# A change to a kernel

A Trainium2 kernel in raw Bass. Each change is traced through the code before it is run; then its result is given, and at the end why.

## The inputs

From the reference program:

~~~python
kernel_name = 'mk_lm_tower_d4_tok_ids512_r4_36b264'
~~~

The reference program's inputs, by name, type and shape:

~~~text
x: int32 [32, 128]
L0_tok_w: float32 [50257, 128]
L0_attn_ln1_w: float32 [4, 128]
L0_attn_ln1_b: float32 [4, 128]
L0_attn_ln2_w: float32 [4, 128]
L0_attn_ln2_b: float32 [4, 128]
L0_attn_s4_log_A_real: float32 [4, 2, 128, 32]
L0_attn_s4_A_imag: float32 [4, 2, 128, 32]
L0_attn_s4_C_re: float32 [4, 2, 128, 32]
L0_attn_s4_C_im: float32 [4, 2, 128, 32]
L0_attn_s4_log_dt: float32 [4, 2, 128]
L0_attn_s4_D: float32 [4, 2, 128]
L0_attn_s4_out_w: float32 [4, 2, 256, 128]
L0_attn_s4_out_b: float32 [4, 2, 256]
L0_attn_ff_w1: float32 [4, 1024, 128]
L0_attn_ff_b1: float32 [4, 1024]
L0_attn_ff_w2: float32 [4, 128, 512]
L0_attn_ff_b2: float32 [4, 128]
L0_ffn_ln1_g: float32 [128]
L0_ffn_ln1_b: float32 [128]
L0_ffn_wq: float32 [128, 128]
L0_ffn_wk: float32 [128, 128]
L0_ffn_wv: float32 [128, 128]
L0_ffn_wo: float32 [128, 128]
L0_ffn_ln2_g: float32 [128]
L0_ffn_ln2_b: float32 [128]
L0_ffn_wr: float32 [128, 64]
L0_ffn_w1: float32 [64, 128, 512]
L0_ffn_b1: float32 [64, 512]
L0_ffn_w2: float32 [64, 512, 128]
L0_ffn_b2: float32 [64, 128]
L1_attn_Wqkv: float32 [384, 128]
L1_attn_gamma: float32 [384]
L1_attn_beta: float32 [384]
L1_attn_Wproj: float32 [128, 128]
L1_attn_bproj: float32 [128]
L1_ffn_ln1_g: float32 [128]
L1_ffn_ln1_b: float32 [128]
L1_ffn_Wq: float32 [128, 128]
L1_ffn_bq: float32 [128]
L1_ffn_Wk: float32 [128, 128]
L1_ffn_bk: float32 [128]
L1_ffn_Wv: float32 [128, 128]
L1_ffn_bv: float32 [128]
L1_ffn_Wo: float32 [128, 128]
L1_ffn_bo: float32 [128]
L1_ffn_gate_W: float32 [128, 8]
L1_ffn_gate_b: float32 [8]
L1_ffn_W1: float32 [8, 128, 512]
L1_ffn_b1: float32 [8, 512]
L1_ffn_W2: float32 [8, 512, 128]
L1_ffn_b2: float32 [8, 128]
L2_attn_w_qkv: float32 [128, 384]
L2_attn_b_qkv: float32 [384]
L2_attn_w_out: float32 [128, 128]
L2_attn_b_out: float32 [128]
L2_ffn_Wg: float32 [128, 8]
L2_ffn_W1: float32 [8, 128, 128]
L2_ffn_b1: float32 [8, 128]
L2_ffn_W2: float32 [8, 128, 128]
L2_ffn_b2: float32 [8, 128]
L2_ffn_gamma: float32 [8, 128]
L2_ffn_beta: float32 [8, 128]
L3_attn_wq: float32 [128, 128]
L3_attn_bq: float32 [128]
L3_attn_wk: float32 [128, 128]
L3_attn_bk: float32 [128]
L3_attn_wv: float32 [128, 128]
L3_attn_bv: float32 [128]
L3_attn_wg: float32 [128, 128]
L3_attn_bg: float32 [128]
L3_ffn_gate_w: float32 [16, 128]
L3_ffn_re_w1: float32 [16, 128, 512]
L3_ffn_re_b1: float32 [16, 512]
L3_ffn_re_w2: float32 [16, 512, 128]
L3_ffn_re_b2: float32 [16, 128]
L3_ffn_se_w1: float32 [2, 128, 512]
L3_ffn_se_b1: float32 [2, 512]
L3_ffn_se_w2: float32 [2, 512, 128]
L3_ffn_se_b2: float32 [2, 128]
~~~

## The kernel

This version passes the check below. Parts that the changes do not touch are left out, as marked.

~~~python
from contextlib import ExitStack
import numpy as np
import concourse.bass as bass
from concourse import mybir
F32 = mybir.dt.float32
BF16 = mybir.dt.bfloat16
I32 = mybir.dt.int32
U32 = mybir.dt.uint32
ALU = mybir.AluOpType
ACT = mybir.ActivationFunctionType
AX_X = mybir.AxisListType.X
P = 128
B = 32
G = 4
NCH = B // G
W = G * P
# ... lines 17 to 41 left out
        sb = lambda name, shape, dt=F32: ctx.enter_context(nc.sbuf_tensor(name, shape, dt))
        self.h = sb("h", [P, B, P])
        self.x = sb("x", [P, B, P])
        self.ident = sb("ident", [P, P])
# ... lines 46 to 51 left out
    for rows, width in ((core.slots_in, P + 1), (core.returned, P)):
# ... lines 53 to 55 left out
class Stage:
# ... lines 57 to 66 left out
    def sb(self, name, shape, dt=F32):
        return self.ctx.enter_context(self.nc.sbuf_tensor(f"{self.name}_{name}", shape, dt))
    def ps(self, name, shape, dt=F32):
        return self.ctx.enter_context(self.nc.psum_tensor(f"{self.name}_{name}", shape, dt))
    def sem(self, name):
        self.sems.append(self.nc.alloc_semaphore(f"{self.name}_{name}"))
        return self.sems[-1]
def chunk(t, c):
    return t[:, bass.ds(c * G, G), :]
def flat(ap):
    return ap.rearrange("p a b -> p (a b)")
# ... lines 78 to 83 left out
            def _(sp):
                with nc.allow_non_contiguous_dma("token ids, one column per sequence"):
                    sp.dma_start(ids[:, :], ins["x"].rearrange("b s -> s b")).then_inc(ids_in, 16)
                sp.dma_start(core.ident[:, :], ins["ident"]).then_inc(const_in, 16)
                sp.wait_ge(const_in, 16)
                sp.wait_ge(ids_in, 16)
            @block.gpsimd
            def _(pool):
                nc.gpsimd.memset(core.zero[:, :], 0.0)
                nc.gpsimd.memset(core.neg_half[:, :], -0.5).then_inc(const_set, 1)
                pool.wait_ge(const_set, 1)
def stage_norm(core, name, src=None, dst=None, rows=None):
    src, dst = src or core.h, dst or core.x
# ... lines 97 to 106 left out
                def _(sp):
                    for k, row in enumerate(rows):
                        sp.dma_start(gain_bias[:, k, :], core.ins[row].partition_broadcast(P)).then_inc(rows_in, 16)
# ... lines 110 to 139 left out
            def _(pool):
                pool.wait_ge(var_done, 1)
                nc.gpsimd.tensor_tensor(rs[:, :], ve[:, :], core.neg_half[:, :], ALU.pow).then_inc(rstd_done, 1)
def s4_kernels(core, kf, ids, free):
    nc, ins = core.nc, core.ins
    N = NL * NS
    with Stage(core, "s4k") as st:
# ... lines 147 to 186 left out
        with nc.Block() as block:
            @block.gpsimd
            def _(pool):
                for b in range(B):
                    nc.gpsimd.indirect_dma_start(core.h[:, b, :], None, ins["L0_tok_w"],
                                                 bass.IndirectOffsetOnAxis(ids[:, b:b + 1], 0)).then_inc(rows_in, 16)
                pool.wait_ge(rows_in, 16 * B)
                pool.wait_ge(coef_done, 1)
                for n, layer in enumerate(range(NL - POOL_LAYERS, NL)):
                    if n:
                        pool.wait_ge(reduced, n)
                    multiply(nc.gpsimd, pool_rows, layer).then_inc(pool_mul, 1)
            @block.sync
            def _(sp):
                for k, name in enumerate(("s4_log_A_real", "s4_A_imag", "s4_C_re", "s4_C_im")):
                    sp.dma_start((raw[:, k - 1, :] if k else logs[:, 0:N]).rearrange("p (l n) -> p l n", n=NS),
                                 ins["L0_attn_" + name].rearrange("i j h n -> h (i j) n")).then_inc(raw_in, 16)
                sp.dma_start(dft[:, :, :], ins["dft"]).then_inc(raw_in, 16)
                with nc.allow_non_contiguous_dma("one value per channel and layer"):
                    sp.dma_start(logs[:, N:N + NL], ins["L0_attn_s4_log_dt"].rearrange("i j h -> h (i j)")).then_inc(raw_in, 16)
                    sp.dma_start(skip[:, :], ins["L0_attn_s4_D"].rearrange("i j h -> h (i j)")).then_inc(raw_in, 16)
                sp.wait_ge(raw_in, 16 * 7)
                start_zeroing(core, sp)
            @block.scalar
            def _(act):
                act.wait_ge(arg_done, 1)
                nc.scalar.activation(flat(trig[:, :, :]), flat(red[:, :, :]), ACT.Sin).then_inc(trig_done, 1)
                for g in range(NL // G):
                    act.wait_ge(tr_done, G * (g + 1))
                    nc.scalar.copy(chunk(ker_t, g), chunk(ps_t, g)).then_inc(trc_done, 1)
                    act.wait_ge(dft_done, g + 1)
                    for m in range(3):
                        nc.scalar.copy(chunk(kf[:, m], g), ps_f[:, g, m, :].rearrange("p (l n) -> p l n", n=P)).then_inc(kf_done, 1)
                act.wait_ge(kf_done, 3 * NL // G)
            @block.vector
            def _(dve):
                steps = [0]
                def then(*made):
                    made[-1].then_inc(chain, 1)
                    steps[0] += 1
                    dve.wait_ge(chain, steps[0])
# ... lines 228 to 298 left out
                src = ang[:, :, :]
                for c in (c1, c2, c3):
                    then(nc.vector.scalar_tensor_tensor(out=red[:, :, :], in0=turns[:, :, :], scalar=-c, in1=src,
                                                        op0=ALU.mult, op1=ALU.add))
                    src = red[:, :, :]
# ... lines 304 to 368 left out
            def _(pe):
                pe.wait_ge(raw_in, 16 * 7)
                for g in range(NL // G):
                    for layer in range(G * g, G * g + G):
                        pe.wait_ge(ker_done, layer + 1)
                        nc.tensor.transpose(ps_t[:, layer, :], ker[:, layer, :], core.ident[:, :]).then_inc(tr_done, 1)
# ... lines 375 to 380 left out
    def __init__(self, core, st, name=""):
        self.nc, self.core = core.nc, core
# ... lines 383 to 385 left out
        self.turn = st.sb(name + "turn", [P, 1])
# ... lines 387 to 463 left out
            def _(dve):
                dve.wait_ge(weights_in, 16 * (8 + DEPTH))
                nc.vector.tensor_scalar(out_w[:, :, 0:P], out_w[:, :, 0:P], 0.5, None, ALU.mult).then_inc(halved, 1)
                nc.vector.tensor_scalar(out_b[:, :, 0:P], out_b[:, :, 0:P], 0.5, None, ALU.mult).then_inc(halved, 1)
                dve.wait_ge(halved, 2)
# ... lines 469 to 474 left out
            def _(sp):
                for d in range(DEPTH):
                    ff.load(sp, d)
            @block.tensor
            def _(pe):
                for d in range(DEPTH):
                    s4.tensor(pe, d)
                    ff.tensor(pe, d)
            @block.scalar
            def _(act):
                for d in range(DEPTH):
                    s4.scalar(act, d)
                    ff.scalar(act, d)
            @block.gpsimd
            def _(pool):
                for d in range(DEPTH):
                    s4.gpsimd(pool, d)
                    ff.gpsimd(pool, d)
            @block.vector
            def _(dve):
                for d in range(DEPTH):
                    s4.vector(dve, d)
                    ff.vector(dve, d)
                dve.wait_ge(ff.res_done, NCH * DEPTH)
S4_STEPS = 2 * NCH
def late(i, n, before=0):
# ... lines 501 to 503 left out
        self.nc, self.core, self.u, self.dft, self.kf = core.nc, core, u, dft, kf
# ... lines 505 to 517 left out
        nc, base = self.nc, S4_STEPS * d
# ... lines 519 to 531 left out
        nc, base = self.nc, S4_STEPS * d
# ... lines 533 to 543 left out
        nc, base = self.nc, S4_STEPS * d
# ... lines 545 to 582 left out
        base = S4_STEPS * d
# ... lines 584 to 593 left out
        base = S4_STEPS * d
# ... lines 595 to 641 left out
        nc, base, norm = self.nc, S4_STEPS * d, self.norm
# ... lines 643 to 661 left out
        nc, base = self.nc, S4_STEPS * d
# ... lines 663 to 683 left out
class FeedForward:
    def __init__(self, core, st, u, norm_cols, b1, b2, ps_u, ps_t, ps_o):
        self.nc, self.core, self.u, self.norm_cols, self.b1, self.b2 = core.nc, core, u, norm_cols, b1, b2
# ... lines 687 to 692 left out
        self.xn = st.sb("xn", [P, 2, G, P])
        self.xt = st.sb("xt", [P, 2, W])
# ... lines 695 to 710 left out
        nc, core, base = self.nc, self.core, NCH * d
# ... lines 712 to 735 left out
    def scale(self, dve, d, i):
        base = NCH * d
        if base + i >= 2:
            dve.wait_ge(self.tr_done, base + i - 1)
        self.norm.scale(dve, self.xn[:, i % 2, :, :], chunk(self.core.x, i), base + i, i % 2).then_inc(self.normed, 1)
    def vector(self, dve, d):
        nc, core, base = self.nc, self.core, NCH * d
# ... lines 743 to 795 left out
        base = NCH * d
# ... lines 797 to 803 left out
        nc, base = self.nc, NCH * d
# ... lines 805 to 818 left out
    def transpose(self, pe, d, i):
        base = NCH * d
        pe.wait_ge(self.normed, base + i + 1)
        if base + i >= 2:
            pe.wait_ge(self.xt_done, base + i - 1)
        if i < 2:
            pe.wait_ge(self.s4.gelu_done, S4_STEPS * (d + 1) - 1 + i)
        for g in range(G):
            last = self.nc.tensor.transpose(self.ps_t[:, i % 2, P * g:P * g + P], self.xn[:, i % 2, g, :],
                                            self.core.ident[:, :])
        last.then_inc(self.tr_done, 1)
    def tensor(self, pe, d):
        nc, base = self.nc, NCH * d
# ... lines 832 to 873 left out
class Attention:
    def __init__(self, core, name, src, wq, wk, wv, softmax, scale, wo=None, bq=None, bk=None, bv=None, bo=None,
                 affine=None, wg=None, bg=None, dst=None, sums=None, norm=None):
        self.norm_to, self.norm_rows = norm or (None, ())
        self.dst, self.sums = dst, sums
        self.core, self.name, self.src = core, name, src
# ... lines 880 to 883 left out
    def run(self):
        core, nc, ins = self.core, self.core.nc, self.core.ins
        softmax, src = self.softmax, self.src
        NU = 2 * B
        with Stage(core, self.name) as st:
# ... lines 889 to 896 left out
            xt, qt, kt = (st.sb(n, [P, 2, W]) for n in ("xt", "qt", "kt"))
# ... lines 898 to 911 left out
            ps_p = st.ps("ps_p", [P, 2, 512])
# ... lines 913 to 924 left out
            with nc.Block() as block:
                @block.sync
                def _(sp):
# ... lines 928 to 932 left out
                    with nc.allow_non_contiguous_dma("one value per feature"):
                        for n in col_names:
                            sp.dma_start(col[n], ins[n].unsqueeze(1)).then_inc(sem["w_in"], 16)
                    for n in row_names:
                        sp.dma_start(row[n], ins[n].unsqueeze(0).partition_broadcast(P)).then_inc(sem["w_in"], 16)
# ... lines 938 to 941 left out
                def _(pe):
# ... lines 943 to 951 left out
                    def project_q(c):
                        pe.wait_ge(sem["xt"], c + 1)
# ... lines 954 to 959 left out
                        mm(ps_m[:, 1, :], w[self.wq][:, :], xt[:, c % 2, :], start=True, stop=True).then_inc(sem["q_mm"], 1)
                    def project_k(c):
                        mm(ps_m[:, 0, :], w[self.wk][:, :], xt[:, c % 2, :], start=True, stop=True).then_inc(sem["k_mm"], 1)
# ... lines 963 to 1052 left out
                def _(act):
                    act.wait_ge(sem["w_in"], 16 * loads)
                    def copy_xt(c):
# ... lines 1056 to 1060 left out
                        if self.affine:
                            nc.scalar.activation(xt[:, c % 2, :], ps_m[:, 0, :], ACT.Identity, bias=col[self.affine[1]],
                                                 scale=col[self.affine[0]]).then_inc(sem["xt"], 1)
                        else:
                            nc.scalar.copy(xt[:, c % 2, :], ps_m[:, 0, :]).then_inc(sem["xt"], 1)
                    def copy_q(c, what, bank, bias, to, is_stationary):
# ... lines 1067 to 1075 left out
                        else:
                            nc.scalar.copy(to[:, c % 2, :], ps_m[:, bank, :]).then_inc(sem[what], 1)
# ... lines 1078 to 1085 left out
                    def copy_pt(n):
# ... lines 1087 to 1089 left out
                        nc.scalar.copy(flat(pt[:, n % 2, :, :]), ps_p[:, n % 2, :]).then_inc(sem["pt"], 1)
                    def copy_ot(c):
# ... lines 1092 to 1094 left out
                        nc.scalar.copy(ot[:, c % 2, :], ps_m[:, 0, :]).then_inc(sem["ot"], 1)
# ... lines 1096 to 1123 left out
                def _(pool):
# ... lines 1125 to 1131 left out
                    for b in range(B):
                        c = b // G
                        if b % G == 0:
                            pool.wait_ge(sem["k" if softmax else "q"], c + 1)
                            if self.bo:
                                pool.wait_ge(sem["x_tr"], c + 1)
                                nc.gpsimd.tensor_tensor(chunk(core.x, c), chunk(core.x, c),
                                                        row[self.bo].broadcast_to((P, G, P)), ALU.add).then_inc(sem["bo"], 1)
# ... lines 1140 to 1157 left out
                def _(dve):
# ... lines 1159 to 1184 left out
                    def shift(n):
# ... lines 1186 to 1190 left out
                        tt(shifted[:, n % 2, :, :], bank4(ps_s[:, n % 2, :]),
                           mx[:, n % 2, :].unsqueeze(2).broadcast_to((P, UNIT, P)),
                           ALU.subtract).then_inc(sem["score_read"], 1)
# ... lines 1194 to 1240 left out
                    for n in range(NU + lag):
# ... lines 1242 to 1259 left out
                        if self.norm_to is not None and n < NU and c >= 2:
# ... lines 1261 to 1264 left out
                    if self.norm_to is not None:
# ... lines 1266 to 1268 left out
                    if self.norm_to is not None:
# ... lines 1270 to 1281 left out
BS = 256
BT = BS // P
C_L0 = 2 * (B * P * 2 // 64)
assert C_L0 == BS
def blocks_of(experts, k):
    return (B * P * k + experts * (BS - 1)) // BS
# ... lines 1288 to 1313 stand in the diff
        self.gates = st.sb("gates", [P, B, k])
        self.to = st.sb("to", [P, B, k], I32)
        self.tags = st.sb("tags", [P, B, k])
        self.blocks = blocks_of(experts, k)
        self.block_expert = st.sb("block_expert", [P, self.blocks], I32)
def stage_route(core, name, r, xt, x_rows, gate_w, gate_b=None, over="probs", gate="share", capacity=None,
                scatter=True):
    nc, ins, E, K = core.nc, core.ins, r.experts, r.k
    cols = B * E
    nbank = -(-cols // 512)
    width = min(cols, 512)
    with Stage(core, name) as st:
        w = st.sb("w", [P, E])
# ... lines 1327 to 1333 stand in the diff
        top, idx = st.sb("top", [P, B, 8]), st.sb("idx", [P, B, 8], U32)
# ... lines 1335 to 1349 stand in the diff
            @block.sync
            def _(sp):
                sp.dma_start(w[:, :], gate_w).then_inc(sem["in"], 16)
                sp.dma_start(iota[:, :, :], ins["iota_row"].unsqueeze(1)).then_inc(sem["in"], 16)
                sp.dma_start(tri[:, :], ins["tri"]).then_inc(sem["in"], 16)
                sp.dma_start(token[:, :], ins["token"]).then_inc(sem["in"], 16)
                if gate_b is not None:
                    sp.dma_start(bias[:, :, :], gate_b.unsqueeze(0).partition_broadcast(P)).then_inc(sem["in"], 16)
# ... lines 1358 to 1378 stand in the diff
                if gate == "softmax":
                    act.wait_ge(sem["keyed"], 1)
                    nc.scalar.activation(flat(topk[:, :, :]), flat(topm[:, :, :]), ACT.Exp).then_inc(sem["keyed_exp"], 1)
                if sc:
                    for b in range(B):
                        sc.scalar(act, b)
            @block.vector
            def _(dve):
                made = [0]
                def then(*i):
                    i[-1].then_inc(sem["chain"], 1)
                    made[0] += 1
                    dve.wait_ge(sem["chain"], made[0])
# ... lines 1392 to 1398 stand in the diff
                dve.wait_ge(sem["mm"], 1)
                got = ps_l[:, :, 0:width].rearrange("p n (b e) -> p (n b) e", e=E)
                if gate_b is not None:
                    then(tt(lg[:, :, :], got, bias[:, :, :].broadcast_to((P, B, E)), ALU.add))
                else:
                    then(nc.vector.tensor_copy(lg[:, :, :], got))
                if over == "probs":
                    then(nc.vector.tensor_reduce(mx[:, :], lg[:, :, :], AX_X, ALU.max))
                    tt(lg[:, :, :], lg[:, :, :], per_tile(mx), ALU.subtract).then_inc(sem["sub"], 1)
# ... lines 1408 to 1413 left out
                    values = lg
                for b in range(B):
                    i = nc.vector.max(top[:, b, :], values[:, b, :])
                then(i)
# ... lines 1418 to 1424 stand in the diff
                    if gate == "softmax":
                        tt(topm[:, :, :], top[:, :, 0:K], top[:, :, 0:1].broadcast_to((P, B, K)),
                           ALU.subtract).then_inc(sem["keyed"], 1)
                        dve.wait_ge(sem["keyed_exp"], 1)
                    else:
                        then(nc.vector.tensor_copy(topk[:, :, :], top[:, :, 0:K]))
# ... lines 1431 to 1454 stand in the diff
                    then(ts(nb[:, :], nb[:, :], magic, None, ALU.add))
                    then(ts(nb[:, :], nb[:, :], magic, None, ALU.subtract))
                    then(nc.vector.tensor_tensor_scan(end[:, :], nb[:, :], nb[:, :], 0.0, ALU.add, ALU.bypass))
                    then(tt(start[:, 0, :], end[:, :], nb[:, :], ALU.subtract))
                    then(ts(start[:, 0, :], start[:, 0, :], float(BS), None, ALU.mult))
                    nblk = r.blocks
                    then(tt(past[:, :, :], end[:, :].unsqueeze(1).broadcast_to((P, nblk, E)),
                            iota[:, 0, 0:nblk].unsqueeze(2).broadcast_to((P, nblk, E)), ALU.is_le))
                    then(nc.vector.tensor_reduce(which[:, :], past[:, :, :], AX_X, ALU.add))
                    then(ts(which[:, :], which[:, :], float(E - 1), None, ALU.min))
                    then(nc.vector.tensor_copy(r.block_expert[:, :], which[:, :]))
                    then(tt(pos[:, :, :], before, start[:, :, :].broadcast_to((P, B, E)), ALU.add))
                else:
                    then(nc.vector.tensor_copy(pos[:, :, :], before))
                for k in range(K):
                    then(tt(picked[:, :, :], pos[:, :, :], oh[:, k, :, :], ALU.mult))
                    then(nc.vector.tensor_reduce(posk[:, :, k], picked[:, :, :], AX_X, ALU.add))
                if capacity is None:
                    then(nc.vector.tensor_copy(r.to[:, :, :], posk[:, :, :]))
                else:
                    then(ts(drop[:, :, :], posk[:, :, :], float(capacity), None, ALU.is_ge))
                    then(ts(posk[:, :, :], posk[:, :, :], float(capacity - 1), None, ALU.min))
                    then(nc.vector.scalar_tensor_tensor(out=slot[:, :, :], in0=idxf[:, :, :], scalar=float(capacity),
                                                        in1=posk[:, :, :], op0=ALU.mult, op1=ALU.add))
                    then(ts(spare[:, :, :], slot[:, :, :], float(SLOTS), None, ALU.subtract))
                    then(tt(spare[:, :, :], spare[:, :, :], drop[:, :, :], ALU.mult))
                    then(tt(slot[:, :, :], slot[:, :, :], spare[:, :, :], ALU.subtract))
# ... lines 1482 to 1489 left out
            def _(pool):
                pool.wait_ge(sem["placed"], 1)
                if sc:
                    sc.gpsimd(pool)
class Scatter:
    STAGED = 4
    def __init__(self, core, st, r, x_rows):
        self.core, self.nc, self.r, self.x_rows = core, core.nc, r, x_rows
        self.staged = st.sb("staged", [P, self.STAGED, r.k, P + 1])
        self.copied, self.tagged = st.sem("copied"), st.sem("tagged")
# ... lines 1500 to 1503 left out
    def scalar(self, act, b):
        K = self.r.k
        self.free(act, b)
        self.nc.scalar.copy(self.staged[:, b % self.STAGED, :, 0:P],
                            self.x_rows[:, b:b + 1, :].broadcast_to((P, K, P))).then_inc(self.copied, 1)
# ... lines 1509 to 1511 left out
    def gpsimd(self, pool):
        K = self.r.k
        pool.wait_ge(self.core.zeroed, 32)
        for b in range(B):
            pool.wait_ge(self.copied, b + 1)
# ... lines 1517 to 1521 left out
        for wrote in self.wrote:
            pool.wait_ge(wrote, 16 * K * B // self.STAGED)
# ... lines 1524 to 1533 left out
def stage_experts(core, name, r, blocks, packed, rows_in, func, grouped, norm=False):
    nc, ins = core.nc, core.ins
    F = 2 * P + 1
    M = packed.shape[2] // F
    with Stage(core, name) as st:
# ... lines 1539 to 1546 left out
        xt, mid = st.sb("xt", [P, 2, BS]), st.sb("mid", [P, 2, M, BS])
# ... lines 1548 to 1562 left out
        per = 3
# ... lines 1564 to 1567 left out
        with nc.Block() as block:
# ... lines 1569 to 1586 left out
            def _(pe):
                def turn(g, k):
                    pe.wait_ge(loaded[k], 16 * per * (g // RING + 1))
                    if late(g, 2):
                        pe.wait_ge(x_t, g - 1)
                    for t in range(BT):
                        last = nc.tensor.transpose(ps_t[:, k % 2, P * t:P * t + P], xin[:, k, t, 0:P], core.ident[:, :])
                    last.then_inc(x_tr, 1)
# ... lines 1595 to 1626 left out
            def _(act):
                def copy_x(g, k):
# ... lines 1629 to 1631 left out
                    nc.scalar.copy(xt[:, k % 2, :], ps_t[:, k % 2, 0:BS]).then_inc(x_t, 1)
# ... lines 1633 to 1739 left out
def stage_combine(core, name, r, add=None, out=None):
    nc, K = core.nc, r.k
    per = G * K
    with Stage(core, name) as st:
        R = 4
        y = st.sb("y", [P, R, K, G, P])
        got = [st.sem(f"got{k}") for k in range(R)]
        added, used, normed, stored = (st.sem(n) for n in ("added", "used", "normed", "stored"))
        norm = Norm(core, st) if out is None else None
        with nc.Block() as block:
            @block.sync
            def _(sp):
                for c in range(NCH):
                    if c >= R:
                        sp.wait_ge(used, per * (c - R + 1))
                    for k in range(K):
                        rows = core.returned[(k * NCH + c) * W:(k * NCH + c) * W + W, :]
                        sp.dma_start(y[:, c % R, k, :, :], rows.rearrange("(g p) d -> p g d", p=P)).then_inc(got[c % R], 16)
            if out is not None:
                @block.scalar
                def _(act):
                    for c in range(NCH):
                        act.wait_ge(used, per * (c + 1))
                        act.dma_start(out[G * c:G * c + G].rearrange("b s d -> s b d"), chunk(core.h, c)).then_inc(stored, 16)
                    act.wait_ge(stored, 16 * NCH)
# ... lines 1765 to 1781 stand in the diff
                            dve.wait_ge(used, per * c + G * k)
                        for g in range(G):
                            b = G * c + g
                            nc.vector.scalar_tensor_tensor(out=core.h[:, b, :], in0=y[:, c % R, k, g, :],
                                                           scalar=r.gates[:, b, k:k + 1], in1=core.h[:, b, :],
                                                           op0=ALU.mult, op1=ALU.add).then_inc(used, 1)
                    if norm:
                        if c:
                            scale(c - 1)
                        dve.wait_ge(used, per * (c + 1))
                        norm.statistics(dve, chunk(core.h, c), c, c % 2)
                dve.wait_ge(used, B * K)
# ... lines 1794 to 1796 left out
def stage_l0_ffn(core, xn):
    nc, ins = core.nc, core.ins
    with Stage(core, "l0f") as st:
        Attention(core, "l0f_att", xn, "L0_ffn_wq", "L0_ffn_wk", "L0_ffn_wv", True, HD ** -0.5, wo="L0_ffn_wo",
                  affine=("L0_ffn_ln1_g", "L0_ffn_ln1_b"), norm=(xn, ("L0_ffn_ln2_g", "L0_ffn_ln2_b"))).run()
# ... lines 1802 to 1808 stand in the diff
def stage_l1_ffn(core):
    nc, ins = core.nc, core.ins
    with Stage(core, "l1f") as st:
        t = st.sb("t", [P, B, P])
        Attention(core, "l1f_att", core.x, "L1_ffn_Wq", "L1_ffn_Wk", "L1_ffn_Wv", True, HD ** -0.5, wo="L1_ffn_Wo",
                  bq="L1_ffn_bq", bk="L1_ffn_bk", bv="L1_ffn_bv", bo="L1_ffn_bo",
                  norm=(t, ("L1_ffn_ln1_g", "L1_ffn_ln1_b"))).run()
# ... lines 1816 to 1822 stand in the diff
def stage_l2_ffn(core):
    nc, ins = core.nc, core.ins
    with Stage(core, "l2f") as st:
# ... lines 1826 to 1832 stand in the diff
def stage_shared(core, name, r, xt, w1, b1, w2, b2, experts):
    nc, ins, S = core.nc, core.ins, experts
    M = w1.shape[2] // P
    with Stage(core, name) as st:
        w1s, w2s = st.sb("w1", [P, S, M * P]), st.sb("w2", [P, S, M, P])
        b1s, b2s = st.sb("b1", [P, S, M]), st.sb("b2", [P, S, P])
        mid = st.sb("mid", [P, 2, M, W])
        ps_u, ps_o = st.ps("ps_u", [P, 4, 512]), st.ps("ps_o", [P, 2, 512])
        loaded, up, acted, down, added, scaled = (st.sem(n) for n in ("loaded", "up", "acted", "down", "added", "scaled"))
        sc = Scatter(core, st, r, core.x)
        N = NCH
        with nc.Block() as block:
            @block.gpsimd
            def _(pool):
                sc.gpsimd(pool)
            @block.sync
            def _(sp):
                sp.dma_start(w1s[:, :, :], w1.rearrange("s p f -> p s f")).then_inc(loaded, 16)
                sp.dma_start(w2s[:, :, :, :], w2.rearrange("s (m p) d -> p s m d", p=P)).then_inc(loaded, 16)
                sp.dma_start(b1s[:, :, :], b1.rearrange("s p m -> p s m")).then_inc(loaded, 16)
                sp.dma_start(b2s[:, :, :], b2.partition_broadcast(P)).then_inc(loaded, 16)
                sp.wait_ge(loaded, 64)
            @block.tensor
            def _(pe):
# ... lines 1857 to 1864 left out
                def second(n):
                    c, s = n // S, n % S
                    pe.wait_ge(acted, M * (n + 1))
                    if n >= 2:
                        pe.wait_ge(added, n - 1)
# ... lines 1870 to 1893 left out
            def _(dve):
# ... lines 1895 to 1900 left out
                for c in range(NCH):
                    last = tt(chunk(core.h, c), chunk(core.h, c), b2s[:, 0:1, :].broadcast_to((P, G, P)), ALU.add)
                last.then_inc(scaled, 1)
                dve.wait_ge(scaled, 3)
                for n in range(S * N):
# ... lines 1906 to 1909 left out
                    if n:
                        dve.wait_ge(added, n)
                    nc.vector.scalar_tensor_tensor(out=chunk(core.h, c), in0=bank4(ps_o[:, n % 2, :]), scalar=1.0 / S,
                                                   in1=chunk(core.h, c), op0=ALU.mult, op1=ALU.add).then_inc(added, 1)
                dve.wait_ge(added, S * N)
def stage_l3_ffn(core, out):
    nc, ins = core.nc, core.ins
    with Stage(core, "l3f") as st:
# ... lines 1918 to 1924 stand in the diff
        stage_experts(core, "l3f_ex", r, r.blocks, ins["L3_ffn_packed"], ins["L3_ffn_rows"], ACT.Gelu, True)
        stage_combine(core, "l3f_co", r, out=out)
MAGIC = float(1.5 * 2 ** 23)
TIE_UP = float(2.0 ** -22)
def stage_l1_attn(core):
    nc, ins = core.nc, core.ins
    T = B * P
    with Stage(core, "l1a") as st:
        spikes = st.sb("spikes", [P, 3, T], BF16)
        tie_up = st.sb("tie_up", [P, 1])
        with Stage(core, "l1p") as s1:
# ... lines 1936 to 1939 left out
            half = s1.sb("half", [P, 2, W])
            big = s1.sb("big", [P, 2, W])
            stats, mv = s1.sb("stats", [P, 3, NCH, 6]), s1.sb("mv", [P, 3, 2])
            ve, rs, scale, shift = (s1.sb(n, [P, 3]) for n in ("ve", "rs", "scale", "shift"))
            ps_t, ps_m = s1.ps("ps_t", [P, 2, 512]), s1.ps("ps_m", [P, 2, 3, 512])
            sem = {n: s1.sem(n) for n in ("in", "set", "tr", "half", "big", "xs", "mm", "read", "stats", "aggr", "var",
                                          "rstd", "affine", "nhalf", "nbig", "spike")}
            with nc.Block() as block:
                @block.sync
                def _(sp):
                    sp.dma_start(w[:, :], ins["L1_attn_WqkvT"]).then_inc(sem["in"], 16)
                    with nc.allow_non_contiguous_dma("one value per feature"):
                        for k, n in enumerate(("L1_attn_gamma", "L1_attn_beta")):
                            sp.dma_start(gamma_beta[:, k, :], ins[n].rearrange("(m p) -> p m", p=P)).then_inc(sem["in"], 16)
                    sp.wait_ge(sem["in"], 48)
                @block.tensor
                def _(pe):
                    def turn(c):
                        if c >= 2:
                            pe.wait_ge(sem["half"], c - 1)
                        for g in range(G):
                            last = nc.tensor.transpose(ps_t[:, c % 2, P * g:P * g + P], core.x[:, G * c + g, :], core.ident[:, :])
                        last.then_inc(sem["tr"], 1)
# ... lines 1963 to 1977 left out
                def _(act):
# ... lines 1979 to 1985 left out
                    for c in range(NCH):
# ... lines 1987 to 1989 left out
                        nc.scalar.copy(qkv[:, :, W * c:W * c + W], ps_m[:, c % 2, :, :]).then_inc(sem["read"], 1)
# ... lines 1991 to 1997 left out
                def _(pool):
                    pool.wait_ge(sem["var"], 1)
                    nc.gpsimd.tensor_tensor(rs[:, :], ve[:, :], core.neg_half[:, 0:3], ALU.pow).then_inc(sem["rstd"], 1)
                @block.vector
                def _(dve):
                    tt, ts = nc.vector.tensor_tensor, nc.vector.tensor_scalar
                    nc.vector.memset(tie_up[:, :], TIE_UP).then_inc(sem["set"], 1)
                    def spike_x(c):
# ... lines 2006 to 2008 left out
                        ts(xs[:, W * c:W * c + W], big[:, c % 2, :], MAGIC, None, ALU.subtract).then_inc(sem["xs"], 1)
# ... lines 2010 to 2029 left out
                    tt(shift[:, :], gamma_beta[:, 1, :], shift[:, :], ALU.subtract).then_inc(sem["aggr"], 1)
                    dve.wait_ge(sem["aggr"], 4)
                    ts(shift[:, :], shift[:, :], TIE_UP, None, ALU.add).then_inc(sem["affine"], 1)
                    for n in range(3 * NCH):
# ... lines 2034 to 2038 left out
                        ts(spikes[:, m, W * c:W * c + W], one, MAGIC, None, ALU.subtract).then_inc(sem["spike"], 1)
                    dve.wait_ge(sem["spike"], 3 * NCH)
        with Stage(core, "l1s") as s2:
# ... lines 2042 to 2056 left out
            with nc.Block() as block:
                @block.sync
                def _(sp):
                    sp.dma_start(wp[:, :], ins["L1_attn_WprojT"]).then_inc(sem["in"], 16)
                    sp.dma_start(bias[:, :, :], ins["L1_attn_bproj"].unsqueeze(0).partition_broadcast(P)).then_inc(sem["in"], 16)
                    sp.dma_start(head_mask[:, :], ins["head_mask"]).then_inc(sem["in"], 16)
                    sp.wait_ge(sem["in"], 48)
# ... lines 2064 to 2069 left out
                def _(pool):
                    pool.wait_ge(sem["set"], 2)
                    pool.wait_ge(sem["in"], 48)
                    for b in range(B):
# ... lines 2074 to 2076 left out
                        if b % G == 0:
                            c = b // G
                            nc.gpsimd.tensor_tensor(chunk(core.h, c), chunk(core.h, c),
                                                    bias[:, :, :].broadcast_to((P, G, P)), ALU.add).then_inc(sem["hb"], 1)
# ... lines 2081 to 2145 left out
                def _(act):
                    for n in range(NU + 3):
# ... lines 2148 to 2156 left out
                        if k == 1 and n < NU and c + 1 < NCH or n == 0:
# ... lines 2158 to 2161 left out
                            nc.scalar.copy(flat(v[:, nxt % 2, :, :]), ps_v[:, 0, 0:W]).then_inc(sem["v"], 1)
                        if k == 5 and c >= 1:
# ... lines 2164 to 2166 left out
                            nc.scalar.copy(ot[:, (c - 1) % 2, :], ps_m[:, 0, :]).then_inc(sem["ot"], 1)
                    act.wait_ge(sem["o_tr"], NCH)
                    act.wait_ge(sem["mm"], NCH - 2)
                    nc.scalar.copy(ot[:, (NCH - 1) % 2, :], ps_m[:, 0, :]).then_inc(sem["ot"], 1)
                @block.vector
                def _(dve):
# ... lines 2173 to 2175 left out
                    nc.vector.tensor_copy(ident_bf[:, :], core.ident[:, :]).then_inc(sem["set"], 1)
# ... lines 2177 to 2186 left out
                    def spike_o(b):
# ... lines 2188 to 2193 left out
                        ts(o[:, c % 2, b % G, :], obig[:, b % 2, :], MAGIC, None, ALU.subtract).then_inc(sem["o"], 1)
# ... lines 2195 to 2240 left out
                def _(dve):
                    nc.vector.memset(acc[:, :, :], 0.0)
                    nc.vector.memset(weight[:, :], 1.0).then_inc(ready, 1)
                    dve.wait_ge(ready, 1)
                    nc.vector.tensor_copy(go[:, :], weight[:, :]).then_inc(ready, 1)
                    dve.wait_ge(ready, 2)
# ... lines 2247 to 2253 left out
def l2_level_end(core, acc, z, ws, weight, go):
    nc = core.nc
    with Stage(core, "l2e") as st:
# ... lines 2257 to 2259 left out
        ps = st.ps("ps", [P, 512])
        log_done, chain, total_done, all_done = (st.sem(n) for n in ("log_done", "chain", "total_done", "all_done"))
        with nc.Block() as block:
            @block.scalar
            def _(act):
                nc.scalar.activation(logz[:, :, :], z[:, :, :], ACT.Ln).then_inc(log_done, 1)
            @block.tensor
            def _(pe):
                pe.wait_ge(total_done, 1)
                nc.tensor.matmul(ps[:, 0:1], ones[:, :], total[:, :], start=True, stop=True).then_inc(all_done, 1)
            @block.vector
            def _(dve):
                made = [0]
                def then(*i):
                    i[-1].then_inc(chain, 1)
                    made[0] += 1
                    dve.wait_ge(chain, made[0])
# ... lines 2277 to 2285 left out
                nc.vector.tensor_reduce(total[:, :], flat(ent[:, :, :]), AX_X, ALU.add).then_inc(total_done, 1)
# ... lines 2287 to 2291 left out
def l2_out(core, acc):
    nc, ins = core.nc, core.ins
    with Stage(core, "l2o") as st:
# ... lines 2295 to 2297 left out
        loaded, turned, copied, mm, biased, added = (st.sem(n) for n in ("loaded", "turned", "copied", "mm", "biased", "added"))
        norm, normed = Norm(core, st), st.sem("normed")
        with nc.Block() as block:
            @block.sync
            def _(sp):
                sp.dma_start(w[:, :], ins["L2_attn_w_out"]).then_inc(loaded, 16)
                sp.dma_start(bias[:, :, :], ins["L2_attn_b_out"].unsqueeze(0).partition_broadcast(P)).then_inc(loaded, 16)
                sp.wait_ge(loaded, 32)
            @block.tensor
            def _(pe):
                def turn(c):
                    if c >= 2:
                        pe.wait_ge(copied, c - 1)
                    for g in range(G):
                        last = nc.tensor.transpose(ps_t[:, c % 2, P * g:P * g + P], acc[:, G * c + g, :], core.ident[:, :])
                    last.then_inc(turned, 1)
                turn(0)
                pe.wait_ge(loaded, 32)
                for c in range(NCH):
                    if c + 1 < NCH:
                        turn(c + 1)
                    pe.wait_ge(copied, c + 1)
                    if c >= 2:
                        pe.wait_ge(added, c - 1)
# ... lines 2322 to 2326 left out
            def _(act):
                for c in range(NCH):
                    act.wait_ge(turned, c + 1)
                    if c >= 2:
                        act.wait_ge(mm, c - 1)
                    nc.scalar.copy(at[:, c % 2, :], ps_t[:, c % 2, :]).then_inc(copied, 1)
            @block.gpsimd
            def _(pool):
                pool.wait_ge(loaded, 32)
                for c in range(NCH):
                    nc.gpsimd.tensor_tensor(chunk(core.h, c), chunk(core.h, c), bias[:, :, :].broadcast_to((P, G, P)),
                                            ALU.add).then_inc(biased, 1)
                    if c:
                        norm.rstd(pool, c - 1, (c - 1) % 2)
                norm.rstd(pool, NCH - 1, (NCH - 1) % 2)
            @block.vector
            def _(dve):
                def scale(c):
                    norm.scale(dve, chunk(core.x, c), chunk(core.h, c), c, c % 2).then_inc(normed, 1)
                for c in range(NCH):
                    dve.wait_ge(mm, c + 1)
                    dve.wait_ge(biased, c + 1)
                    nc.vector.tensor_tensor(chunk(core.h, c), bank4(ps_o[:, c % 2, :]), chunk(core.h, c), ALU.add).then_inc(added, 1)
                    dve.wait_ge(added, c + 1)
# ... lines 2351 to 2361 left out
        core = Core(nc, ctx, ins)
# ... lines 2363 to 2383 left out
def host_layout(inputs):
# ... lines 2385 to 2402 left out
    for layer, w1, b1, w2, rows in (("L0_ffn", "w1", "b1", "w2", ("b2",)), ("L1_ffn", "W1", "b1", "W2", ("b2",)),
# ... lines 2404 to 2406 left out
        E = w1.shape[0]
# ... lines 2408 to 2436 left out
~~~

## The check

Each version is built for the chip and then run in the instruction-level simulator with its race detector on. The run must end, and the outputs must be finite and agree with the reference within bounds. A version can fail by a data race, a semaphore race, a deadlock, NaN or inf, wrong values, a read of memory that it has not written, or a refusal by the build. The simulator fills memory that was never written with NaN and refuses most reads of bytes that still belong to an earlier tile.

## Change 1, to the kernel above

~~~diff
--- before.py
+++ after.py
@@ -1288,26 +1288,6 @@
 MAX_K = 4
 TAG = 2 * MAX_K * B * P
 SLOTS = max(64, blocks_of(8, 1), blocks_of(8, 2), blocks_of(16, 4)) * BS
-def stage_transpose(core, name, src, dst):
-    nc = core.nc
-    with Stage(core, name) as st:
-        ps = st.ps("ps", [P, 2, 512])
-        turned, copied = st.sem("turned"), st.sem("copied")
-        with nc.Block() as block:
-            @block.tensor
-            def _(pe):
-                for c in range(NCH):
-                    if c >= 2:
-                        pe.wait_ge(copied, c - 1)
-                    for g in range(G):
-                        last = nc.tensor.transpose(ps[:, c % 2, P * g:P * g + P], src[:, G * c + g, :], core.ident[:, :])
-                    last.then_inc(turned, 1)
-            @block.scalar
-            def _(act):
-                for c in range(NCH):
-                    act.wait_ge(turned, c + 1)
-                    nc.scalar.copy(dst[:, W * c:W * c + W], ps[:, c % 2, :]).then_inc(copied, 1)
-                act.wait_ge(copied, NCH)
 class Routing:
     def __init__(self, core, st, experts, k, layer):
         self.experts, self.k, self.tag = experts, k, TAG * (layer + 1)
@@ -1327,7 +1307,7 @@
         bias = st.sb("bias", [P, 1, E])
         iota = st.sb("iota", [P, 1, P])
         token = st.sb("token", [P, B])
-        tri, tri_bf = st.sb("tri", [P, P]), st.sb("tri_bf", [P, P], BF16)
+        tri, after_bf = st.sb("tri", [P, P]), st.sb("after_bf", [P, P], BF16)
         ones_bf = st.sb("ones_bf", [P, P], BF16)
         lg, pr = st.sb("lg", [P, B, E]), st.sb("pr", [P, B, E])
         mx, z, rz = (st.sb(n, [P, B]) for n in ("mx", "z", "rz"))
@@ -1335,15 +1315,16 @@
         idxf = st.sb("idxf", [P, B, K])
         topk, topm = st.sb("topk", [P, B, K]), st.sb("topm", [P, B, K])
         oh = st.sb("oh", [P, K, B, E], BF16)
-        cnt, cum = st.sb("cnt", [P, B, E], BF16), st.sb("cum", [P, B + 1, E], BF16)
+        cnt, cum = st.sb("cnt", [P, E, B], BF16), st.sb("cum", [P, E, B], BF16)
+        run, base = st.sb("run", [P, E, B]), st.sb("base", [P, E])
         pos, picked = st.sb("pos", [P, B, E]), st.sb("picked", [P, B, E])
         posk, slot = st.sb("posk", [P, B, K]), st.sb("slot", [P, B, K])
         drop, spare = st.sb("drop", [P, B, K]), st.sb("spare", [P, B, K])
         nb, end, start = st.sb("nb", [P, E]), st.sb("end", [P, E]), st.sb("start", [P, 1, E])
         past, which = st.sb("past", [P, r.blocks, E]), st.sb("which", [P, r.blocks])
-        ps_l, ps_p = st.ps("ps_l", [P, nbank, 512]), st.ps("ps_p", [P, nbank, 512])
+        ps_l, ps_p = st.ps("ps_l", [P, nbank, 512]), st.ps("ps_p", [P, max(nbank, 2), 512])
         sem = {n: st.sem(n) for n in ("in", "mm", "sub", "exp", "chain", "counted", "pos", "placed", "keyed",
-                                      "keyed_exp")}
+                                      "keyed_exp", "x_turned", "x_copied")}
         loads = 4 + (gate_b is not None)
         sc = Scatter(core, st, r, x_rows) if scatter else None
         with nc.Block() as block:
@@ -1358,21 +1339,34 @@
                 sp.wait_ge(sem["in"], 16 * loads)
             @block.tensor
             def _(pe):
+                per = width // E
+                def turn(c):
+                    for g in range(G):
+                        last = nc.tensor.transpose(ps_p[:, c % 2, P * g:P * g + P], x_rows[:, G * c + g, :], core.ident[:, :])
+                    last.then_inc(sem["x_turned"], 1)
+                turn(0)
+                turn(1)
                 pe.wait_ge(sem["in"], 16 * loads)
-                per = width // E
-                for b in range(B):
-                    last = nc.tensor.matmul(ps_l[:, b // per, E * (b % per):E * (b % per) + E], xt[:, P * b:P * b + P],
-                                            w[:, :], start=True, stop=True)
+                for c in range(NCH):
+                    pe.wait_ge(sem["x_copied"], c + 1)
+                    for b in range(G * c, G * c + G):
+                        last = nc.tensor.matmul(ps_l[:, b // per, E * (b % per):E * (b % per) + E], xt[:, P * b:P * b + P],
+                                                w[:, :], start=True, stop=True)
+                    if c + 2 < NCH:
+                        turn(c + 2)
                 last.then_inc(sem["mm"], 1)
                 pe.wait_ge(sem["counted"], 1)
                 cnt_f, cum_f = flat(cnt[:, :, :]), flat(cum[:, :, :])
                 for n in range(nbank):
                     s = slice(width * n, width * n + width)
-                    nc.tensor.matmul(ps_p[:, n, 0:width], tri_bf[:, :], cnt_f[:, s], start=True, stop=False)
+                    nc.tensor.matmul(ps_p[:, n, 0:width], after_bf[:, :], cnt_f[:, s], start=True, stop=False)
                     nc.tensor.matmul(ps_p[:, n, 0:width], ones_bf[:, :], cum_f[:, s], start=False, stop=True)
-                nc.tensor.matmul(ps_l[:, 0, 0:E], ones_bf[:, :], cum[:, B, :], start=True, stop=True).then_inc(sem["pos"], 1)
+                nc.tensor.matmul(ps_l[:, 0, 0:E], ones_bf[:, :], cum[:, :, B - 1], start=True, stop=True).then_inc(sem["pos"], 1)
             @block.scalar
             def _(act):
+                for c in range(NCH):
+                    act.wait_ge(sem["x_turned"], c + 1)
+                    nc.scalar.copy(xt[:, W * c:W * c + W], ps_p[:, c % 2, :]).then_inc(sem["x_copied"], 1)
                 if over == "probs":
                     act.wait_ge(sem["sub"], 1)
                     nc.scalar.activation(flat(pr[:, :, :]), flat(lg[:, :, :]), ACT.Exp).then_inc(sem["exp"], 1)
@@ -1392,7 +1386,7 @@
                 tt, ts = nc.vector.tensor_tensor, nc.vector.tensor_scalar
                 per_tile = lambda a: a[:, :].unsqueeze(2).broadcast_to((P, B, E))
                 dve.wait_ge(sem["in"], 16 * loads)
-                nc.vector.tensor_copy(tri_bf[:, :], tri[:, :])
+                ts(after_bf[:, :], tri[:, :], 1.0, None, ALU.subtract)
                 nc.vector.memset(ones_bf[:, :], 1.0)
                 for k in range(K):
                     ts(r.tags[:, :, k], token[:, :], float(k * B * P - r.tag), None, ALU.add)
@@ -1418,7 +1412,24 @@
                 for b in range(B):
                     i = nc.vector.max_index(idx[:, b, :], top[:, b, :], values[:, b, :])
                 then(i)
-                nc.vector.tensor_copy(idxf[:, :, :], idx[:, :, 0:K])
+                then(nc.vector.tensor_copy(idxf[:, :, :], idx[:, :, 0:K]))
+                for k in range(K):
+                    i = tt(oh[:, k, :, :], iota[:, :, 0:E].broadcast_to((P, B, E)),
+                           idxf[:, :, k:k + 1].broadcast_to((P, B, E)), ALU.is_equal)
+                then(i)
+                by_tile = lambda t: t[:, :, :].rearrange("p e b -> p b e")
+                counts = oh[:, 0, :, :]
+                for k in range(1, K):
+                    then(tt(by_tile(cnt), counts, oh[:, k, :, :], ALU.add))
+                    counts = by_tile(cnt)
+                if K == 1:
+                    then(nc.vector.tensor_copy(by_tile(cnt), counts))
+                then(nc.vector.tensor_tensor_scan(flat(run[:, :, :]), flat(cnt[:, :, :]), flat(cnt[:, :, :]), 0.0,
+                                                  ALU.add, ALU.bypass))
+                then(nc.vector.memset(base[:, 0:1], 0.0),
+                     nc.vector.tensor_copy(base[:, 1:E], run[:, 0:E - 1, B - 1]))
+                tt(cum[:, :, :], run[:, :, :], base[:, :].unsqueeze(2).broadcast_to((P, E, B)),
+                   ALU.subtract).then_inc(sem["counted"], 1)
                 if gate == "value":
                     then(nc.vector.tensor_copy(r.gates[:, :, :], top[:, :, 0:K]))
                 else:
@@ -1431,24 +1442,9 @@
                     then(nc.vector.tensor_reduce(z[:, :], topk[:, :, :], AX_X, ALU.add))
                     then(nc.vector.reciprocal(rz[:, :], z[:, :]))
                     then(tt(r.gates[:, :, :], topk[:, :, :], rz[:, :].unsqueeze(2).broadcast_to((P, B, K)), ALU.mult))
-                for k in range(K):
-                    i = tt(oh[:, k, :, :], iota[:, :, 0:E].broadcast_to((P, B, E)),
-                           idxf[:, :, k:k + 1].broadcast_to((P, B, E)), ALU.is_equal)
-                then(i)
-                counts = oh[:, 0, :, :]
-                for k in range(1, K):
-                    then(tt(cnt[:, :, :], counts, oh[:, k, :, :], ALU.add))
-                    counts = cnt[:, :, :]
-                if K == 1:
-                    then(nc.vector.tensor_copy(cnt[:, :, :], counts))
-                then(nc.vector.memset(cum[:, 0, :], 0.0))
-                for b in range(B):
-                    if b == B - 1:
-                        tt(cum[:, b + 1, :], cum[:, b, :], cnt[:, b, :], ALU.add).then_inc(sem["counted"], 1)
-                    else:
-                        then(tt(cum[:, b + 1, :], cum[:, b, :], cnt[:, b, :], ALU.add))
                 dve.wait_ge(sem["pos"], 1)
-                before = ps_p[:, :, 0:width].rearrange("p n (b e) -> p (n b) e", e=E)
+                before = flat(ps_p[:, 0:nbank, 0:width]).rearrange("p (e b) -> p b e", b=B) if nbank > 1 else \
+                    ps_p[:, 0, 0:width].rearrange("p (e b) -> p b e", b=B)
                 if capacity is None:
                     magic = float(1.5 * 2 ** 23)
                     then(ts(nb[:, :], ps_l[:, 0, 0:E], 1.0 / BS, (BS - 1.0) / BS - (BS - 1.0) / (2 * BS), ALU.mult, ALU.add))
@@ -1765,17 +1761,19 @@
             if norm:
                 @block.gpsimd
                 def _(pool):
+                    if add is not None:
+                        for c in range(NCH):
+                            nc.gpsimd.tensor_tensor(chunk(core.h, c), chunk(core.h, c), chunk(add, c),
+                                                    ALU.add).then_inc(added, 1)
                     for c in range(NCH):
                         norm.rstd(pool, c, c % 2)
             @block.vector
             def _(dve):
-                if add is not None:
-                    for c in range(NCH):
-                        nc.vector.tensor_tensor(chunk(core.h, c), chunk(core.h, c), chunk(add, c), ALU.add).then_inc(added, 1)
-                    dve.wait_ge(added, NCH)
                 def scale(c):
                     norm.scale(dve, chunk(core.x, c), chunk(core.h, c), c, c % 2).then_inc(normed, 1)
                 for c in range(NCH):
+                    if add is not None:
+                        dve.wait_ge(added, c + 1)
                     dve.wait_ge(got[c % R], 16 * K * (c // R + 1))
                     for k in range(K):
                         if k:
@@ -1802,7 +1800,6 @@
         r = Routing(core, st, 64, 2, 0)
         with Stage(core, "l0f_xt") as st2:
             xt = st2.sb("xt", [P, B * P])
-            stage_transpose(core, "l0f_tr", xn, xt)
             stage_route(core, "l0f_rt", r, xt, xn, ins["L0_ffn_wr"], capacity=C_L0)
         stage_experts(core, "l0f_ex", r, 64, ins["L0_ffn_packed"], ins["L0_ffn_rows"], ACT.Gelu_apprx_tanh, False)
         stage_combine(core, "l0f_co", r, add=core.x)
@@ -1816,7 +1813,6 @@
         r = Routing(core, st, 8, 1, 1)
         with Stage(core, "l1f_xt") as st2:
             xt = st2.sb("xt", [P, B * P])
-            stage_transpose(core, "l1f_tr", t, xt)
             stage_route(core, "l1f_rt", r, xt, t, ins["L1_ffn_gate_W"], ins["L1_ffn_gate_b"], gate="value")
         stage_experts(core, "l1f_ex", r, r.blocks, ins["L1_ffn_packed"], ins["L1_ffn_rows"], ACT.Gelu_apprx_tanh, True)
         stage_combine(core, "l1f_co", r)
@@ -1826,7 +1822,6 @@
         r = Routing(core, st, 8, 2, 2)
         with Stage(core, "l2f_xt") as st2:
             xt = st2.sb("xt", [P, B * P])
-            stage_transpose(core, "l2f_tr", core.x, xt)
             stage_route(core, "l2f_rt", r, xt, core.x, ins["L2_ffn_Wg"], over="logits", gate="softmax")
         stage_experts(core, "l2f_ex", r, r.blocks, ins["L2_ffn_packed"], ins["L2_ffn_rows"], ACT.Relu, True, norm=True)
         stage_combine(core, "l2f_co", r)
@@ -1918,7 +1913,6 @@
         r = Routing(core, st, 16, 4, 3)
         with Stage(core, "l3f_xt") as st2:
             xt = st2.sb("xt", [P, B * P])
-            stage_transpose(core, "l3f_tr", core.x, xt)
             stage_route(core, "l3f_rt", r, xt, core.x, ins["L3_ffn_gate_wT"], gate="softmax", scatter=False)
             stage_shared(core, "l3f_sh", r, xt, ins["L3_ffn_se_w1"], ins["L3_ffn_se_b1"], ins["L3_ffn_se_w2"],
                          ins["L3_ffn_se_b2"], 2)
~~~

### Trace

1. The hunks in order.
 - `stage_transpose` is removed, with its PSUM `ps` and semaphores `turned` and `copied`.
 - `stage_route` buffers: `tri_bf` becomes `after_bf`; `cnt` becomes [P,E,B] and `cum` [P,E,B]; `run` [P,E,B] F32 and `base` [P,E] are new; `ps_p` becomes `max(nbank, 2)` banks; `x_turned` and `x_copied` are new.
 - PE: transposes of `x_rows` into `ps_p`, matmuls in chunks, `after_bf`, and the `cum[:, :, B - 1]` operand.
 - ACT: eight copies from `ps_p` to `xt`.
 - DVE setup: `after_bf = tri - 1`.
 - DVE middle: one-hots, counts, a scan, `base` and `cum`, moved ahead of the gates; the old block is deleted and `before` gets a new view.
 - `stage_combine`: the add of `add` into `core.h` moves from DVE to Pool.
 - Four callers drop the `stage_transpose` call.

2. PSUM size. E=64 gives cols 2048, nbank 4, so 4+4 = 8 banks, exactly the 8 that exist and the same as before. E=8 gives cols 256 and 1+2 banks; E=16 gives cols 512 and 1+2. The index `c % 2` needs two banks, and `max(nbank, 2)` supplies them.

3. SBUF size. At E=64, `run` adds 64·32·4 = 8192 bytes and `base` 256, while `cum` shrinks by 128. The printed route buffers come to roughly 82 KiB, and h, x, xn and xt to 64 KiB, well below the usable 208 KiB. Other live buffers sit in left-out lines, so the full total cannot be formed, but the growth is small.

4. Do the transposes overwrite a bank still being read? PE issues `turn(0)` to bank 0 and `turn(1)` to bank 1. Trip c=0 waits `x_copied` 1, multiplies b=0..3, then `turn(2)` writes bank 0, whose copy 0 is complete. Trip c=3 waits for 4, then `turn(5)` writes bank 1, last read by copy 3. Trip c=7 waits for 8, and `c + 2 < NCH` is false. ACT copy c waits `x_turned` c+1. At each moment PE writes a bank other than the one ACT reads.

5. Can PE and ACT block each other? ACT's copies 0 and 1 need only the two leading turns. PE's first wait is `in`, fed by SP alone. Each later turn needs a copy whose turn was issued two trips earlier. On ACT the copies stand ahead of the `sub` wait, and `sub` needs `mm`, which needs only the copies and `in`. There is no cycle.

6. Is `xt` written before the matmul reads it? Block c reads columns 512c..512c+511, which ACT copy c writes, and the wait is `x_copied` ≥ c+1. PE reaches 8 before `mm`, so `stage_shared` also finds a complete `xt`. In the closure, `last` inside `turn` is local, so `last.then_inc(sem["mm"], 1)` attaches to matmul b=31. The Trainium skill page on TensorE states that matmuls complete in program order, which makes one increment enough.

7. Who writes `x_rows` and `core.ident` first? `ident` is loaded and waited for under `const_in` in setup. The removed stage had PE read the same `src` as the first instruction of its own Block, so the first reader is still PE. The barrier of Stage and Block lies in left-out lines, but the predecessor stage and reading engine are unchanged.

8. Reuse of `ps_p` for positions. The matmuls to `ps_p` follow `counted`, and PE has already passed `x_copied` 8, so ACT's reads are over. `start=True` on the first matmul of each bank resets the accumulation bits, and the second with `start=False` adds over the same columns. The transposes leave nothing that matters. `ps_l[:, 0, 0:E]` is rewritten after DVE read the logits, since `counted` comes after the chained copy to `lg`.

9. Is the arithmetic the same? The old value is triᵀ·cnt + onesᵀ·cum_exclusive. The new one is (tri−1)ᵀ·cnt + onesᵀ·cum_inclusive. Since cum_inclusive = cum_exclusive + cnt, the added onesᵀ·cnt cancels the −1 whatever `tri` contains. The total `cum[:, :, B - 1]` equals the old `cum[:, B, :]`. Entries of `after_bf` are `tri` minus one; for a 0/1 `tri` they are −1 and 0, exact in BF16.

10. The scan. `flat(run)` is e-major with b inner. The scan with ADD and BYPASS from 0.0 runs across experts, up to B·K = 128 for K=4, in an F32 output. `base[:, e] = run[:, e-1, 31]` with `base[:, 0] = 0`. For e=0, b=0: `cum` = cnt. For e=1, b=0: run[1,0] − run[0,31] = cnt[1,0]. For e=63, b=31: the sum of that expert's 32 counts. Distinct top-k indices give at most 32, and even a repeated index gives at most 128; both are exact in BF16. The only BF16 outputs are an elementwise add, copy and subtract, while the running sum is F32.

11. Same-engine dependencies on DVE. The Trainium skill page on VectorE warns that the drain does not protect a read after write. `idxf` is now inside `then`. The one-hots end with `then(i)`, each count add has `then`, and the scan has `then`. The pair memset/copy of `base` increments only on the copy. Does that cover the memset? The two stand in one strict-FIFO queue, so the waited completion of the copy follows the memset, and one instruction also intervenes before the use. `after_bf` and `ones_bf` are likewise ahead of many chained instructions and of `counted`. For K=4, trips k=2,3 read and write `by_tile(cnt)` at identical addresses, with a wait between trips.

12. The K=1 branch copies `oh[:, 0]` into `by_tile(cnt)`. Both sides are [P,B,E], so `cnt` is fully written. `gate == "value"` then only copies `top`; the moved block consumes nothing from the gates.

13. Does `before` match the new column order? Column e·32+b of `cnt_f` lands in bank (e·32+b)//512 at that remainder. For nbank 4, width is 512, so the flattened banks are contiguous and `(e b) -> b e` gives [P,32,64]. For E=8, width 256 stays in bank 0, and the slice avoids the spare bank. For E=16, width 512 fills bank 0. DVE reads after `pos`, which is on the last matmul. `pos`, `start` and `oh` keep shape (B,E). Each instruction has at most one tensor from PSUM.

14. `stage_combine`. `add` is given only in l0, with `add=core.x` and `out` None, so the Pool block exists. Pool issues eight SBUF adds, incrementing `added`. Its operands are not in PSUM, and nothing in the adds waits for DVE. DVE at c=0 waits for 1, at c=3 for 4 and at c=7 for 8 before touching h chunk c.

15. Does `scale(c - 1)` overwrite `core.x` before Pool has read it? At trip c=1, `scale(0)` writes x chunk 0, and trip 0 had already waited `added` 1. At c=7, `scale(6)` follows `added` ≥ 7. The final scale follows 8. `norm.rstd` comes after the adds on Pool, while DVE can perform the statistics of chunk 0 before needing it. Its own waits are left out but its order over c is unchanged. Pool's chunks ahead of DVE are disjoint.

16. Weighing. No fault was met. The riskiest new accesses are `turn(c + 2)` into a `ps_p` bank just read by ACT, closed by `pe.wait_ge(sem["x_copied"], c + 1)`, and the write of `core.x` over Pool's addend, closed by `dve.wait_ge(added, c + 1)`. The new count layout agrees algebraically and by index. The remaining doubt lies in left-out Stage and Norm lines and in full space totals. The forecast is a pass.

Verdict before the run: it passes the check (chance of passing: 92 in 100).

### Result

The version passed the check.

## Why change 1 passed

A near version failed with a data race:

~~~text
RaceCondition: Single-core race (core 0)
READ(l0f_rt_idxf) without proper synchronization with prior op WRITE(l0f_rt_idxf) which is DVE instruction #2576, but this READ is only synchronized with DVE instructions through #2575.
Prior Instruction I-10215 : DVE TensorCopy wait:S[l0f_rt_chain]>=7 out=[dt.float32@l0f_rt_idxf_set:[[64, 128], [1, 64]]] in=[dt.uint32@l0f_rt_idx_set:[[256, 128], [8, 32], [1, 2]]] 
Current Instruction I-10216 : DVE TensorTensor out=[dt.bfloat16@l0f_rt_oh_set:[[4096, 128], [1, 2048]]] in=[dt.float32@l0f_rt_iota_set:[[128, 128], [0, 32], [1, 64]], dt.float32@l0f_rt_idxf_set:[[64, 128], [2, 32], [0, 64]]] op=AluOpType.is_equal 
~~~

From that version to this one:

~~~diff
--- before.py
+++ after.py
@@ -1413,5 +1413,5 @@
                     i = nc.vector.max_index(idx[:, b, :], top[:, b, :], values[:, b, :])
                 then(i)
-                nc.vector.tensor_copy(idxf[:, :, :], idx[:, :, 0:K])
+                then(nc.vector.tensor_copy(idxf[:, :, :], idx[:, :, 0:K]))
                 for k in range(K):
                     i = tt(oh[:, k, :, :], iota[:, :, 0:E].broadcast_to((P, B, E)),
~~~

The most exposed place is the moved one-hot block. `idxf` is written by one DVE instruction and read by the very next, the `ALU.is_equal` compare into `oh`. This version writes `then(nc.vector.tensor_copy(idxf[:, :, :], idx[:, :, 0:K]))`. `then` increments `chain` on the copy and makes DVE wait for that count before the compare issues.

The near version had the bare copy. Its message names the pair: I-10215 writes `l0f_rt_idxf`, and I-10216 reads it with no wait, synchronized only through DVE #2575 while the write is #2576. The differing line supplies exactly the missing count.

Before the move, the bare copy was safe. The gate code stood between it and the compares, and its `then(...)` calls waited on later DVE instructions, which covered the earlier copy.

The deciding rule comes from the message, and the Trainium skill's VectorE page agrees: program order and the drain do not make a same-engine read after write safe. The page measured stale reads for a scalar operand and for a tile's tail. This exact pair on a chip is not run.

The two accesses that step 16 ranked as riskiest hold by `pe.wait_ge(sem["x_copied"], c + 1)` before each `turn(c + 2)`, and by `dve.wait_ge(added, c + 1)` before DVE touches chunk c.

The trace in hindsight. The forecast was right. Step 11 decided it: it found `idxf` inside `then` and cited the VectorE warning, which is the point the near version fails on. Step 16 ranked two other accesses as riskiest.

Step 3 is false in "roughly 82 KiB": for E=64, K=2 and 95 blocks, the printed `stage_route` buffers sum to 89,468 bytes, about 87.4 KiB, before Scatter's `staged` adds 4,128. Step 10 is false in "The only BF16 outputs are an elementwise add, copy and subtract": `oh` is also BF16, written by `is_equal`, and `ones_bf` by a memset. Step 13 is loose in "`pos`, `start` and `oh` keep shape (B,E)": `start` is [P, 1, E] and is only broadcast to (P, B, E) in the add; its layout is unchanged, so the conclusion stands.

Steps 3, 7 and 15 rested partly on left-out lines. The pass settles, for the simulator, the space total and the Stage and Norm doubts.

To carry over. When a block is moved up next to its producer on VectorE, check that a wait that covers the producer, or an explicit drain, now stands between the two, because the waits it relied on may belong to the code that used to stand between them.
